# A change to a kernel

A Trainium2 kernel in raw Bass. Each change is traced through the code before it is run; then its result is given, and at the end why.

## The inputs

From the reference program:

~~~python
kernel_name = 'mk_adj_ffn_d4_adj_r2_c92a9f'
~~~

The reference program's inputs, by name, type and shape:

~~~text
x: float32 [2048, 128]
adj: int32 [2048, 2048]
L0_gnn_W: float32 [128, 128]
L0_gnn_b: float32 [128]
L0_ffn_W_in: float32 [128, 644]
L0_ffn_conv_w: float32 [384, 4]
L0_ffn_conv_b: float32 [384]
L0_ffn_dt_bias: float32 [4]
L0_ffn_A_log: float32 [4]
L0_ffn_D: float32 [4]
L0_ffn_norm_w: float32 [256]
L0_ffn_W_out: float32 [256, 128]
L0_ffn_W_lin: float32 [128, 128]
L0_ffn_b_lin: float32 [128]
L1_gnn_W1: float32 [128, 128]
L1_gnn_b1: float32 [128]
L1_gnn_W2: float32 [128, 128]
L1_gnn_b2: float32 [128]
L1_gnn_W3: float32 [128, 128]
L1_gnn_b3: float32 [128]
L1_gnn_a: float32 [2, 128]
L1_ffn_Wg: float32 [128, 8]
L1_ffn_bg: float32 [8]
L1_ffn_W1: float32 [8, 128, 256]
L1_ffn_b1: float32 [8, 256]
L1_ffn_W2: float32 [8, 256, 128]
L1_ffn_b2: float32 [8, 128]
L2_gnn_Wq: float32 [128, 128]
L2_gnn_Wk: float32 [128, 128]
L2_ffn_attention_mask: float32 [8, 1, 1, 2048]
L2_ffn_wr: float32 [128, 1]
L2_ffn_br: float32 [1]
L2_ffn_w1: float32 [128, 512]
L2_ffn_b1: float32 [512]
L2_ffn_w2: float32 [512, 128]
L2_ffn_b2: float32 [128]
L3_gnn_W: float32 [128, 128]
L3_gnn_a: float32 [256, 1]
L3_ffn_Wt: float32 [512, 128]
L3_ffn_bt: float32 [512]
L3_ffn_sl_cvx: float32 [512, 8]
L3_ffn_of_cvx: float32 [512, 8]
L3_ffn_sl_ccv: float32 [512, 8]
L3_ffn_of_ccv: float32 [512, 8]
L3_ffn_alpha: float32 [512]
L3_ffn_Wc: float32 [128, 512]
L3_ffn_bc: float32 [512]
L3_ffn_Wg: float32 [128, 512]
L3_ffn_bg: float32 [512]
L3_ffn_Wd: float32 [512, 128]
L3_ffn_bd: float32 [128]
~~~

## The kernel

This version passes the check below. Parts that the changes do not touch are left out, as marked.

~~~python
import numpy as np
import concourse.bass as bass
from concourse import mybir
from contextlib import ExitStack
F32 = mybir.dt.float32
BF16 = mybir.dt.bfloat16
I32 = mybir.dt.int32
ALU = mybir.AluOpType
ACT = mybir.ActivationFunctionType
AX = mybir.AxisListType.X
P = 128
N = 2048
D = 128
T = N // P
BLK = 512
NB = N // BLK
EPS = 1e-5
DEBUG = 0
LAYERS = 8
DIN, DST, KC, NH, HD = 256, 64, 4, 4, 64
XB = DIN + DST
E1, H1 = 8, 256
HT1 = E1 * H1 // P
H2 = 512
KSEL = N // 2 - 1
FF, PP = 512, 8
FT = FF // P
NEG = -1e30
FILL = -3.0e38
def build(nc, ins, out, dbg):
    with ExitStack() as ctx:
        def sb(name, shape, dt=F32):
            return ctx.enter_context(nc.sbuf_tensor(name, shape, dt))
        def sem(name):
            return ctx.enter_context(nc.semaphore(name))
        ps = ctx.enter_context(nc.psum_tensor("ps", [P, 8, BLK], F32))
        ps_wide = ps[:, :, :].rearrange("p (b k) n -> p b (k n)", b=2)
# ... lines 38 to 41 left out
        ident = sb("ident", [P, P])
        identb = sb("identb", [P, P], BF16)
        ones = sb("ones", [P, P])
        upper = sb("upper", [P, P])
        negtri = sb("negtri", [P, P])
        tri = sb("tri", [P, P])
        tric = sb("tric", [P, P])
        selx = sb("selx", [96, 32], BF16)
        seld = sb("seld", [96, 16], BF16)
        dW = sb("dW", [P, D // 2])
        stats = sb("stats", [P, T, 6])
        mv = sb("mv", [P, T, 2])
        lnv = sb("lnv", [P, 4, T])
        deg = sb("deg", [P, T])
        XT = xnT[:, 4:4 + N]
        W = {}
        def weight(name, shape):
            W[name] = sb("w_" + name, shape)
            return W[name]
# ... lines 61 to 77 left out
        AR = 19300
        W2E_AT = AR - HT1 * D
        arena = sb("arena", [P, AR])
        at = [0]
        def lay(*shape, dt=F32, parts=P, fresh=False, to=None):
            if fresh:
                at[0] = 0
            if to is not None:
                at[0] = to
            size = int(np.prod(shape))
            words = size if dt == F32 else (size + 1) // 2
            v = arena[0:parts, at[0]:at[0] + words]
            at[0] += words
            assert at[0] <= AR, at[0]
            if dt != F32:
                v = v.bitcast(dt)[:, 0:size]
            names = "abcd"[:len(shape)]
            if len(shape) > 1:
                v = v.rearrange(f"p ({' '.join(names)}) -> p {' '.join(names)}", **dict(zip(names, shape)))
            return v
# ... lines 98 to 106 left out
        def in_turn(eng, name, s, ins_):
            steps[name] += 1
            ins_.then_inc(s, 1)
            eng.wait_ge(s, steps[name])
        n_w = [0]
        block = ctx.enter_context(nc.Block())
        def bcast(v, n):
            return v.unsqueeze(len(v.shape)).broadcast_to(list(v.shape) + [n])
# ... lines 115 to 123 left out
        CT = lay(N, parts=DST)
        BT = xn[0:DST, :, :].rearrange("p t d -> p (t d)")
        xdt = lay(2, DIN); xdd = lay(2, DIN)
        rowin = lay(2, NH, P)
        EM = lay(2, NH, P)
# ... lines 129 to 136 left out
        DI = lay(NH, P)
# ... lines 138 to 192 left out
        RE = 6
# ... lines 194 to 212 left out
        h2_ps = sem("h2_ps"); h2_ready = sem("h2_ready"); o2_ps = sem("o2_ps"); o2_read = sem("o2_read")
        GF = 32
        NG = D // GF
        xg = lay(NG, N, dt=BF16, parts=3 * GF, fresh=True)
        xp3 = lay(3, N, dt=BF16)
        res = lay(N)
        Rp = lay(2, N, to=NG * N // 2)
        rowp = lay(2, N)
        sa = lay(2, FT)
        AF = [lay(N), lay(N), lay(N, to=0), lay(N)]
        big = mask[:, :, :].rearrange("p t n -> p (t n)").bitcast(F32)
        acc = big[:, 0:FT * N].rearrange("p (f n) -> p f n", f=FT)
        CL = big[:, FT * N:FT * N + N]; G = big[:, FT * N + N:FT * N + 2 * N]
        cvx = big[:, FT * N + 2 * N:FT * N + 3 * N]; ccv = big[:, FT * N + 3 * N:FT * N + 4 * N]
        xp3_ready = sem("xp3_ready"); xg_in = sem("xg_in"); sel_ready = sem("sel_ready")
        even_ps = sem("even_ps"); diff_ps = sem("diff_ps"); odd_ps = sem("odd_ps")
        diff_done = sem("diff_done"); row_done = sem("row_done"); gain_done = sem("gain_done")
        pair_sum = sem("pair_sum"); pair_rise = sem("pair_rise"); pair_acc = sem("pair_acc")
        acc_step = sem("acc_step")
        z_ready = sem("z_ready"); af_ready = sem("af_ready"); af_used = sem("af_used")
        cl_ps = sem("cl_ps"); cl_ready = sem("cl_ready"); gt_ready = sem("gt_ready")
        sa_ready = sem("sa_ready"); fused_ready = sem("fused_ready"); trop_mix = sem("trop_mix"); f_ps = sem("f_ps")
        ld = []
        def load(eng, dst, src):
            ld.append(1)
            eng.dma_start(dst, src).then_inc(w_loaded, 16)
        small_loads = [
            ("W0T", "W0T"), ("win", "win"), ("woutT", "woutT"), ("wlin", "wlin"), ("W1n", "W1n"), ("W2n", "W2n"),
# ... lines 241 to 246 left out
        N_W = len(small_loads) + len(row_loads) + 1 + 4 + 1 + 1
        def dump(sp, q):
            if DEBUG and q < LAYERS:
                sp.wait_ge(x_ready, q + 1)
                sp.dma_start(dbg[q].rearrange("(t p) d -> p t d", p=P), x[:, :, :]).then_inc(dbg_done, 16)
                sp.wait_ge(dbg_done, 16 * (q + 1))
        @block.sync
        def _(sp):
# ... lines 255 to 279 left out
            if LAYERS > 7:
                sp.wait_ge(xp3_ready, 1)
                for g in range(NG):
                    for k in range(3):
                        sp.dma_start(xg[k:3 * (GF - 1) + k + 1:3, g, :], xp3[g * GF:(g + 1) * GF, k, :]).then_inc(xg_in, 16)
            if LAYERS < 8:
                sp.wait_ge(x_ready, LAYERS)
# ... lines 287 to 294 left out
        def _(pool):
            def pin(i):
                in_turn(pool, "pool", pool_step, i)
# ... lines 298 to 316 left out
            pin(pool.affine_select(out=selx[:], in_=selx[:], compare_op=ALU.is_ge, fill=0.0, base=2,
                                   pattern=[[3, GF]], channel_multiplier=-1))
            pool.tensor_tensor(seld[:], selx[:, 0:GF:2], selx[:, 1:GF:2], ALU.subtract).then_inc(sel_ready, 1)
            pool.memset(xnT[:, 0:4], 0.0).then_inc(consts, 1)
            if LAYERS > 1:
# ... lines 322 to 334 left out
            def max_over_tokens(a):
                pool.wait_ge(a["smax_ready"], 1)
                pool.partition_all_reduce(a["S"], a["smax"], P, bass.bass_isa.ReduceOp.max).then_inc(a["S_ready"], 1)
            if LAYERS > 2:
                max_over_tokens(A1)
            if LAYERS > 6:
                max_over_tokens(A3)
            def tropical():
                A3t = acc[:, FT - 1, :]
                def pair(j, slot, first=False):
                    pool.wait_ge(row_done, j + 1)
                    if first:
                        pool.tensor_tensor(A3t, Rp[:, slot, :], rowp[:, slot, :], ALU.add).then_inc(pair_sum, 1)
                        return
                    pool.tensor_tensor(Rp[:, slot, :], Rp[:, slot, :], rowp[:, slot, :], ALU.add).then_inc(pair_sum, 1)
                    pool.wait_ge(gain_done, j)
                    pool.tensor_tensor(A3t, A3t, Rp[:, 1 - slot, :], ALU.add).then_inc(pair_acc, 1)
                    pool.wait_ge(pair_acc, j)
                    pool.wait_ge(pair_sum, j + 1)
                    pool.tensor_tensor(Rp[:, slot, :], Rp[:, slot, :], A3t, ALU.subtract).then_inc(pair_rise, 1)
                pool.wait_ge(acc_step, FT)
                pair(0, 0, first=True)
                pool.wait_ge(pair_sum, 1)
                pool.memset(Rp[:, 0, :], 0.0).then_inc(pair_rise, 1)
                pair(1, 1)
                with pool.Fori(1, D // 4) as i:
                    for s in range(2):
                        pair(i * 2 + s, s)
                pool.wait_ge(gain_done, D // 2)
                pool.tensor_tensor(A3t, A3t, Rp[:, 1, :], ALU.add).then_inc(pair_acc, 1)
                for f in range(FT):
                    pool.wait_ge(trop_mix, f + 1)
                    pool.wait_ge(gt_ready, NB * (f + 1))
                    pin(pool.tensor_tensor(cvx, cvx, CL, ALU.subtract))
                    pin(pool.tensor_tensor(cvx, cvx, G, ALU.mult))
                    pool.tensor_tensor(acc[:, f, :], cvx, CL, ALU.add).then_inc(fused_ready, 1)
            if LAYERS > 7:
                tropical()
        @block.tensor
        def _(pe):
            mm, tr = pe.matmul, pe.transpose
            def norm_transposes(q):
                for t in range(T):
                    pe.wait_ge(xn_ready, T * q + t + 1)
                    i = tr(ps[:, t // 4, (t % 4) * P:(t % 4 + 1) * P], xn[:, t, :], ident[:])
                    if t % 4 == 3:
                        i.then_inc(xnT_ps, 1)
            def tok(t):
                return XT[:, t * P:(t + 1) * P]
# ... lines 384 to 402 left out
            def mamba():
# ... lines 404 to 411 left out
                for c in range(T):
                    if c >= 2:
                        pe.wait_ge(xs_ready, c - 1)
                    for k in range(KC):
                        mm(ps[:, c % 2, 0:XB], xnT[:, 1 + c * P + k:1 + c * P + k + P], wk[:, k, 0:XB], start=(k == 0), stop=False)
                    mm(ps[:, c % 2, 0:XB], ones[0:1, :], W["convb_row"][:], start=False, stop=True).then_inc(xb_ps, 1)
                    if c >= 2:
                        pe.wait_ge(z_read, c - 1)
# ... lines 420 to 438 left out
                def rows(c):
                    pe.wait_ge(rowin_ready, c + 1)
                    if c >= 2:
                        pe.wait_ge(M_ready, c - 1)
                    for h in range(NH):
                        i = tr(ps[:, c % 2, h * P:(h + 1) * P], rowin[:, c % 2, h, :], ident[:])
                    i.then_inc(row_ps, 1)
                    mm(ps[:, 2 + c % 2, 0:P], BT[:, c * P:(c + 1) * P], CT[:, c * P:(c + 1) * P],
                       start=True, stop=True).then_inc(G_ps, 1)
# ... lines 448 to 544 left out
                def up(u):
                    b, e = units[u]
                    for k in range(2):
                        n = 2 * u + k
                        if n >= 4:
                            pe.wait_ge(h1_ready, n - 3)
                        mm(ps[:, n % 4, :], W["w1e"][:, (2 * e + k) * P:(2 * e + k + 1) * P],
                           XT[:, b * BLK:(b + 1) * BLK], start=True, stop=True).then_inc(h1_ps, 1)
# ... lines 553 to 578 left out
            def cosine():
# ... lines 580 to 587 left out
                for b in range(NB):
                    mm(ps[:, b, :], W["wqT"][:], XT[:, b * BLK:(b + 1) * BLK], start=True, stop=True).then_inc(QT_ps, 1)
                pe.wait_ge(QT_ready, NB)
                for t in range(T):
# ... lines 592 to 599 left out
                def score(n):
                    b, jt = items[n]
                    if n >= 2:
                        pe.wait_ge(sc_exp, n - 1)
                    mm(ps[:, n % 2, :], QT[:, jt * P:(jt + 1) * P], KnT[:, b * BLK:(b + 1) * BLK],
                       start=True, stop=True).then_inc(sc_ps, 1)
                def apply(n):
                    b, jt = items[n]
                    pe.wait_ge(p_ready, n + 1)
                    if jt == 0 and b:
                        pe.wait_ge(a2_read, b)
                    for i in range(4):
                        m = mm(ps[:, 2 + i, 0:D + 1], Er[:, n % RE, i * P:(i + 1) * P], xn1[:, jt, :],
                               start=(jt == 0), stop=(jt == T - 1))
                    m.then_inc(p_used, 1)
# ... lines 615 to 622 left out
            def depths():
# ... lines 624 to 634 left out
                HTILES = H2 // P
                def up(b):
                    for k in range(HTILES):
                        n = b * HTILES + k
                        if n >= 4:
                            pe.wait_ge(h2_ready, n - 3)
                        mm(ps[:, n % 4, :], W["w1m"][:, k * P:(k + 1) * P], XT[:, b * BLK:(b + 1) * BLK],
                           start=True, stop=True).then_inc(h2_ps, 1)
                def down(b):
                    pe.wait_ge(h2_ready, (b + 1) * HTILES)
                    for i in range(4):
                        t = 4 * b + i
                        if t >= 4:
                            pe.wait_ge(o2_read, t - 3)
                        for k in range(HTILES):
                            m = mm(ps[:, 4 + t % 4, 0:D], hT2[:, b % 2, k, i * P:(i + 1) * P], W["w2m"][:, k, :],
                                   start=(k == 0), stop=(k == HTILES - 1))
                        m.then_inc(o2_ps, 1)
# ... lines 653 to 659 left out
            if LAYERS > 6:
                attention(A3, 6, W["WVu3"], D + 2)
            def tropical():
                norm_transposes(7)
                pe.wait_ge(xg_in, 16 * 3 * NG)
                pe.wait_ge(sel_ready, 1)
                def spread(bank, sel, g):
                    for b in range(NB):
                        m = mm(ps[:, bank + b, :], sel.broadcast_to([3 * GF, P]), xg[:, g, b * BLK:(b + 1) * BLK],
                               start=True, stop=True)
                    return m
                for g in range(NG):
                    with pe.Fori(0, GF // 2) as i:
                        j = i + g * (GF // 2)
                        pe.wait_ge(acc_step, j * 6 + (FT + 1 - 3))
                        spread(0, selx[:, bass.ds(i * 2, 1)], g).then_inc(even_ps, 1)
                        pe.wait_ge(acc_step, j * 6 + (FT + 1))
                        spread(4, seld[:, bass.ds(i, 1)], g).then_inc(diff_ps, 1)
                        pe.wait_ge(diff_done, j + 1)
                        spread(4, selx[:, bass.ds(i * 2 + 1, 1)], g).then_inc(odd_ps, 1)
                for f in range(FT):
                    for g, w in enumerate(("Wc", "Wg")):
                        if f:
                            pe.wait_ge(cl_ready if g == 0 else gt_ready, NB * f)
                        elif g == 0:
                            pe.wait_ge(acc_step, 3 * D + FT + 1)
                        for b in range(NB):
                            mm(ps[:, 4 * g + b, :], W[w][:, f * P:(f + 1) * P], XT[:, b * BLK:(b + 1) * BLK],
                               start=True, stop=True).then_inc(cl_ps, 1)
                pe.wait_ge(fused_ready, FT)
                pe.wait_ge(cl_ready, NB * FT)
                pe.wait_ge(gt_ready, NB * FT)
                for t in range(T):
                    if t >= 8:
                        pe.wait_ge(x_ready, 7 + t - 7)
                    for f in range(FT):
                        m = mm(ps[:, t % 8, 0:D], acc[:, f, t * P:(t + 1) * P], W["Wd"][:, f, :], start=(f == 0), stop=(f == FT - 1))
                    m.then_inc(f_ps, 1)
# ... lines 698 to 700 left out
        def _(act):
            A = act.activation
            def ain(i):
                in_turn(act, "act", act_step, i)
            for jt in range(4):
                act.dma_start(stage_adj[:, jt, :], ins["adjT"][jt * P:(jt + 1) * P, :]).then_inc(adj_in[jt], 16)
            def norm(q):
                act.wait_ge(var_ready, q + 1)
                A(lnv[:, 1, :], lnv[:, 0, :], ACT.Sqrt).then_inc(sqrt_ready, 1)
                for b in range(NB):
                    act.wait_ge(xnT_ps, NB * q + b + 1)
                    A(XT[:, b * BLK:(b + 1) * BLK], ps[:, b, :], ACT.Copy).then_inc(xnT_ready, 1)
            norm(0)
            def mamba():
# ... lines 715 to 719 left out
                for c in range(T):
                    act.wait_ge(xb_ps, c + 1)
                    A(xs[:, c, :], ps[:, c % 2, 0:XB], ACT.Silu).then_inc(xs_ready, 1)
                    act.wait_ge(z_ps, c + 1)
                    A(small[:, 0, c * NH:(c + 1) * NH], ps[:, 2 + c % 2, DIN:DIN + NH], ACT.Copy).then_inc(dt_read, 1)
                    A(sz[:, c, :], ps[:, 2 + c % 2, 0:DIN], ACT.Silu).then_inc(z_read, 1)
                for g, dst in enumerate((BT, CT)):
                    for b in range(NB):
                        n = g * NB + b
                        act.wait_ge(bcT_ps, n + 1)
                        A(dst[:, b * BLK:(b + 1) * BLK], ps[0:DST, 4 + n % 4, :], ACT.Silu,
                          bias=W["convb_bc"][:, g:g + 1]).then_inc(bcT_ready, 1)
                A(Aneg, W["alog"][:], ACT.Exp).then_inc(alog_exp, 1)
                act.wait_ge(sp_e_ready, 1)
# ... lines 734 to 748 left out
                for c in range(T):
                    ain(A(yscr[:, 0, :], sz[:, c, :], ACT.Square, accum_out=small[:, 11, c:c + 1]))
                A(small[:, 11, T:2 * T], small[:, 11, 0:T], ACT.Copy).then_inc(sq_done, 1)
                act.wait_ge(yrms_var, 1)
                A(small[:, 11, 2 * T:3 * T], small[:, 11, T:2 * T], ACT.Sqrt).then_inc(yrms_sqrt, 1)
                for c in range(T):
                    act.wait_ge(yT_ps, c + 1)
                    if c >= 2:
                        act.wait_ge(mo_ps, c - 1)
                    A(yT[:, c % 2, :, :].rearrange("p k n -> p (k n)"), ps[:, c % 2, 0:2 * P], ACT.Copy).then_inc(yT_ready, 1)
            if LAYERS > 1:
                mamba()
            def attention(a, q):
                norm(q)
                act.wait_ge(a["arg_ready"], 1)
                A(a["ex"].rearrange("p k h t -> p (k h t)"), a["arg"].rearrange("p k h t -> p (k h t)"), ACT.Exp).then_inc(a["ex_ready"], 1)
                for h in range(a["heads"]):
                    for b in range(NB):
                        act.wait_ge(a["row_ps"], h * NB + b + 1)
                        A(a["row"][h][:, b * BLK:(b + 1) * BLK], ps[:, b, :], ACT.Copy).then_inc(a["row_ready"], 1)
            if LAYERS > 2:
                attention(A1, 2)
            def experts():
                norm(3)
                for b in range(NB):
                    act.wait_ge(emT_ps, b + 1)
                    A(emT[:, b * BLK:(b + 1) * BLK], ps[0:E1, b, :], ACT.Copy).then_inc(emT_ready, 1)
                for u in range(NB * E1):
                    e = u % E1
                    if u >= 4:
                        act.wait_ge(o1_ps, (u - 4) + (u - 4) // E1 + 2)
                    for k in range(2):
                        n = 2 * u + k
                        act.wait_ge(h1_ps, n + 1)
                        A(hT1[:, u % 4, k, :], ps[:, n % 4, :], ACT.Gelu, bias=W["b1c"][:, 2 * e + k:2 * e + k + 1]).then_inc(h1_ready, 1)
            if LAYERS > 3:
                experts()
            def cosine():
                norm(4)
                for b in range(NB):
                    act.wait_ge(QT_ps, b + 1)
                    A(QT[:, b * BLK:(b + 1) * BLK], ps[:, b, :], ACT.Copy).then_inc(QT_ready, 1)
                act.wait_ge(norm_sq, 1)
                A(qs[:, 2:4, :], qs[:, 0:2, :], ACT.Sqrt).then_inc(norm_sqrt, 1)
                for b in range(NB):
                    act.wait_ge(KnT_ps, b + 1)
                    A(KnT[:, b * BLK:(b + 1) * BLK], ps[:, b, :], ACT.Copy).then_inc(KnT_ready, 1)
                for n in range(NB * T):
                    jt = n % T
# ... lines 798 to 803 left out
            def depths():
                norm(5)
                for b in range(NB):
                    act.wait_ge(wrow_ps, b + 1)
                    A(wrow[:, b * BLK:(b + 1) * BLK], ps[:, b, :], ACT.Copy).then_inc(wrow_ready, 1)
                for n in range(NB * (H2 // P)):
                    b, k = divmod(n, H2 // P)
                    act.wait_ge(h2_ps, n + 1)
                    if b >= 2 and k == 0:
                        act.wait_ge(o2_ps, 4 * (b - 1))
                    A(hT2[:, b % 2, k, :], ps[:, n % 4, :], ACT.Gelu_apprx_tanh, bias=W["b1m"][:, k:k + 1]).then_inc(h2_ready, 1)
            if LAYERS > 5:
                depths()
            if LAYERS > 6:
                attention(A3, 6)
                act.wait_ge(elu_ready, 1)
                A(elu_m, elu_m, ACT.Exp).then_inc(elu_exp, 1)
            def tropical():
                norm(7)
                A(sa[:, 0, :], W["alpha"][:], ACT.Sigmoid).then_inc(sa_ready, 1)
                LT = FT - 1
                def pair(j, slot, first=False):
                    act.wait_ge(diff_ps, j + 1)
                    if not first:
                        act.wait_ge(pair_acc, j - 1)
                    A(Rp[:, slot, :], ps_wide[:, 1, :], ACT.Relu, bias=dW[:, bass.ds(j, 1)]).then_inc(diff_done, 1)
                    act.wait_ge(odd_ps, j + 1)
                    if not first:
                        act.wait_ge(pair_sum, j - 1)
                    A(rowp[:, slot, :], ps_wide[:, 1, :], ACT.Identity, bias=W["Wt"][:, LT, bass.ds(j * 2 + 1, 1)]).then_inc(row_done, 1)
                def gain(j, slot):
                    act.wait_ge(pair_rise, j + 1)
                    A(Rp[:, slot, :], Rp[:, slot, :], ACT.Relu).then_inc(gain_done, 1)
                pair(0, 0, first=True)
                pair(1, 1, first=True)
                gain(0, 0)
                with act.Fori(1, D // 4) as i:
                    for s in range(2):
                        pair(i * 2 + s, s)
                        gain(i * 2 + (s - 1), 1 - s)
                gain(D // 2 - 1, 1)
                n = 0
                for f in range(FT):
                    if f:
                        act.wait_ge(fused_ready, f)
                    for b in range(NB):
                        act.wait_ge(cl_ps, 8 * f + b + 1)
                        A(CL[:, b * BLK:(b + 1) * BLK], ps[:, b, :], ACT.Gelu, bias=W["bc"][:, f:f + 1]).then_inc(cl_ready, 1)
                    for b in range(NB):
                        act.wait_ge(cl_ps, 8 * f + NB + b + 1)
                        A(G[:, b * BLK:(b + 1) * BLK], ps[:, 4 + b, :], ACT.Sigmoid, bias=W["bgt"][:, f:f + 1]).then_inc(gt_ready, 1)
                    act.wait_ge(z_ready, f + 1)
                    for sl, of in (("slx", "ofx"), ("slc", "ofc")):
                        for p in range(PP):
                            if n >= 4:
                                act.wait_ge(af_used, n - 3)
                            A(AF[n % 4], acc[:, f, :], ACT.Identity, bias=W[of][:, f, p:p + 1],
                              scale=W[sl][:, f, p:p + 1]).then_inc(af_ready, 1)
                            n += 1
# ... lines 863 to 865 left out
        def _(dve):
            V = nc.vector
            def din(i):
                in_turn(dve, "dve", dve_step, i)
            def newton_rsqrt(v, s, r, tmp):
                din(V.reciprocal(r, s))
                din(V.tensor_tensor(tmp, v, r, ALU.mult))
                din(V.tensor_tensor(tmp, tmp, s, ALU.add))
                din(V.tensor_scalar(tmp, tmp, 0.5, None, ALU.mult))
                din(V.reciprocal(r, tmp))
            def norm(q):
                if DEBUG and q:
                    dve.wait_ge(dbg_done, 16 * q)
                for t in range(T):
                    i = V.bn_stats(stats[:, t, :], x[:, t, :])
                din(i)
                for t in range(T):
                    i = V.bn_aggr(mv[:, t, :], stats[:, t, :])
                din(i)
                V.tensor_scalar(lnv[:, 0, :], mv[:, :, 1], EPS, None, ALU.add).then_inc(var_ready, 1)
                dve.wait_ge(sqrt_ready, q + 1)
                newton_rsqrt(lnv[:, 0, :], lnv[:, 1, :], lnv[:, 2, :], lnv[:, 3, :])
                for t in range(T):
                    V.tensor_scalar(xn[:, t, :], x[:, t, :], mv[:, t, 0:1], lnv[:, 2, t:t + 1], ALU.subtract, ALU.mult).then_inc(xn_ready, 1)
            def split3(hi, mid, lo, src):
                din(V.tensor_copy(hi, src))
                din(V.tensor_tensor(src, src, hi, ALU.subtract))
                din(V.tensor_copy(mid, src))
                din(V.tensor_tensor(lo, src, mid, ALU.subtract))
# ... lines 895 to 907 left out
            for t in range(T):
# ... lines 909 to 913 left out
                i = V.scalar_tensor_tensor(x[:, t, :], R0[:, t % 8, :], rdeg[:, t:t + 1], x[:, t, :], ALU.mult, ALU.add)
                i.then_inc(agg_read if t < T - 1 else x_ready, 1)
            dve.wait_ge(x_ready, 1)
            def mamba():
                norm(1)
                dve.wait_ge(cw_loaded, 16)
                V.tensor_tensor(wk, cwb, W["win"][:, DIN + NH:].unsqueeze(1).broadcast_to([P, KC, DIN + 2 * DST]), ALU.mult).then_inc(wk_ready, 1)
                for h in range(NH):
                    i = V.tensor_scalar(DI[:, h, :], ident[:], W["Dh"][:, h:h + 1], None, ALU.mult)
# ... lines 923 to 925 left out
                def h4(u):
                    return u.rearrange("p (c h) -> p c h", h=NH)
# ... lines 928 to 950 left out
                def rowin_of(c):
                    if c >= 2:
                        dve.wait_ge(row_ps, c - 1)
                    for h in range(NH):
                        i = V.tensor_scalar(rowin[:, c % 2, h, :], negtri[:], small[:, 9, c * NH + h:c * NH + h + 1], None, ALU.add)
                    i.then_inc(rowin_ready, 1)
                rowin_of(0)
                def weigh(c):
                    dve.wait_ge(E_ready, c + 1)
                    dve.wait_ge(G_ps, c + 1)
                    V.tensor_tensor(EM[:, c % 2, :, :], EM[:, c % 2, :, :],
                                    ps[:, 2 + c % 2, 0:P].unsqueeze(1).broadcast_to([P, NH, P]), ALU.mult).then_inc(M_ready, 1)
# ... lines 963 to 1022 left out
                def values(h):
                    Fv, XP = a["Fv"], a["XP"][h]
                    for k in range(2):
                        V.tensor_tensor(Fv[:, :, k, 0:dh], VS[:, :, h * dh:(h + 1) * dh], bcast(ex[:, k, h, :], dh), ALU.mult)
                        i = V.tensor_copy(Fv[:, :, k, dh:w1], ex[:, k, h, :].unsqueeze(2))
                    din(i)
                    din(V.tensor_copy(XP[:, :, :, 0, :], Fv))
                    din(V.tensor_tensor(Fv, Fv, XP[:, :, :, 0, :], ALU.subtract))
                    din(V.tensor_copy(XP[:, :, :, 1, :], Fv))
                    V.tensor_tensor(XP[:, :, :, 2, :], Fv, XP[:, :, :, 1, :], ALU.subtract).then_inc(a["xp_ready"], 1)
                    dve.wait_ge(a["xp_ready"], h + 1)
                values(0)
                def masks(k, jt):
                    h, b = divmod(k, NB)
                    n = k * T + jt
                    if jt == 0:
                        dve.wait_ge(a["row_ready"], NB * h + b + 1)
                    if n >= ring:
                        dve.wait_ge(a["m_used"], n - ring + 1)
                    mk = mask[:, jt, b * BLK:(b + 1) * BLK]
                    din(V.scalar_tensor_tensor(a["M1"][:, n % ring, :], a["row"][h][:, b * BLK:(b + 1) * BLK],
                                               a["thr"][:, h, jt:jt + 1], mk, ALU.is_ge, ALU.mult))
                    V.tensor_tensor(a["M2"][:, n % ring, :], mk, a["M1"][:, n % ring, :], ALU.subtract).then_inc(a["m_ready"], 1)
# ... lines 1046 to 1082 left out
            def experts():
# ... lines 1084 to 1099 left out
                for u in range(NB * E1):
# ... lines 1101 to 1112 left out
                    m.then_inc(o1_read if u < NB * E1 - 1 else x_ready, 1)
                    dve.wait_ge(*((o1_read, n) if u < NB * E1 - 1 else (x_ready, 4)))
            if LAYERS > 3:
                experts()
            def cosine():
# ... lines 1118 to 1141 left out
                def evacuate(b):
                    dve.wait_ge(p_used, T * (b + 1))
                    for i in range(4):
                        m = V.reciprocal(ab[:, 2, 4 * b + i:4 * b + i + 1], ps[:, 2 + i, D:D + 1])
                    din(m)
                    din(V.tensor_tensor(ab[:, 2, 4 * b:4 * b + 4], ab[:, 2, 4 * b:4 * b + 4], ab[:, 0, 4 * b:4 * b + 4], ALU.mult))
                    for i in range(4):
                        t = 4 * b + i
                        m = V.scalar_tensor_tensor(x[:, t, :], ps[:, 2 + i, 0:D], ab[:, 2, t:t + 1], x[:, t, :], ALU.mult, ALU.add)
                    m.then_inc(a2_read if b < NB - 1 else x_ready, 1)
                for n in range(NB * T):
                    b, jt = divmod(n, T)
                    dve.wait_ge(sc_exp, n + 1)
                    V.tensor_tensor(Er[:, n % RE, :], Er[:, n % RE, :], mask[:, jt, b * BLK:(b + 1) * BLK], ALU.mult).then_inc(p_ready, 1)
                    if jt == 1 and b:
                        evacuate(b - 1)
# ... lines 1158 to 1161 left out
            def depths():
# ... lines 1163 to 1181 left out
                for t in range(T):
                    dve.wait_ge(o2_ps, t + 1)
                    din(V.tensor_tensor(junk[:, 0:D], ps[:, 4 + t % 4, 0:D], W["b2m"][:], ALU.add))
                    V.scalar_tensor_tensor(x[:, t, :], junk[:, 0:D], sw[:, t:t + 1], x[:, t, :], ALU.mult,
                                           ALU.add).then_inc(o2_read if t < T - 1 else x_ready, 1)
                    if t < T - 1:
                        dve.wait_ge(o2_read, t + 1)
# ... lines 1189 to 1191 left out
            def elu():
                V.tensor_scalar(elu_m, h3, 0.0, None, ALU.min).then_inc(elu_ready, 1)
                din(V.scalar_tensor_tensor(x[:, :, :], h3, 0.0, x[:, :, :], ALU.max, ALU.add))
                dve.wait_ge(elu_exp, 1)
                V.scalar_tensor_tensor(x[:, :, :], elu_m, -1.0, x[:, :, :], ALU.add, ALU.add).then_inc(x_ready, 1)
                dve.wait_ge(x_ready, 7)
            if LAYERS > 6:
                attention(A3, 6, D + 2)
                elu()
            def tropical():
                norm(7)
                for f in range(FT):
                    V.memset(acc[:, f, :], FILL).then_inc(acc_step, 1)
                dve.wait_ge(xn_ready, 8 * T)
                V.tensor_tensor(x[:, :, :], x[:, :, :], W["bd"][:].unsqueeze(1).broadcast_to([P, T, D]),
                                ALU.add).then_inc(acc_step, 1)
                dve.wait_ge(acc_step, FT + 1)
                dve.wait_ge(xnT_ready, 8 * NB)
                din(V.tensor_copy(xp3[:, 0, :], XT))
                din(V.tensor_tensor(res, XT, xp3[:, 0, :], ALU.subtract))
                din(V.tensor_copy(xp3[:, 1, :], res))
                V.tensor_tensor(dW[:], W["Wt"][:, FT - 1, 0:D:2], W["Wt"][:, FT - 1, 1:D:2], ALU.subtract)
                V.tensor_tensor(xp3[:, 2, :], res, xp3[:, 1, :], ALU.subtract).then_inc(xp3_ready, 1)
                with dve.Fori(0, D // 2) as i:
                    for s in range(2):
                        dve.wait_ge(row_done if s else even_ps, i + 1)
                        for f in range(FT - 1):
                            dve.wait_ge(acc_step, i * 6 + (3 * s + f + 1 + FT + 1 - 3))
                            V.scalar_tensor_tensor(acc[:, f, :], ps_wide[:, s, :], W["Wt"][:, f, bass.ds(i * 2 + s, 1)],
                                                   acc[:, f, :], ALU.add, ALU.max).then_inc(acc_step, 1)
                dve.wait_ge(acc_step, 3 * D + FT + 1)
                dve.wait_ge(sa_ready, 1)
                din(V.tensor_scalar(sa[:, 1, :], sa[:, 0, :], -1.0, 1.0, ALU.mult, ALU.add))
                n = 0
                for f in range(FT):
                    if f == FT - 1:
                        dve.wait_ge(pair_acc, D // 2)
                    V.tensor_scalar(acc[:, f, :], acc[:, f, :], W["bt"][:, f:f + 1], None, ALU.add).then_inc(z_ready, 1)
                for f in range(FT):
                    for dst, op in ((cvx, ALU.max), (ccv, ALU.min)):
                        if f and op == ALU.max:
                            dve.wait_ge(fused_ready, f)
                        for p in range(1, PP):
                            dve.wait_ge(af_ready, n + 2 if p == 1 else n + 1)
                            if p == 1:
                                V.tensor_tensor(dst, AF[n % 4], AF[(n + 1) % 4], op).then_inc(af_used, 2)
                                n += 2
                            else:
                                V.tensor_tensor(dst, dst, AF[n % 4], op).then_inc(af_used, 1)
                                n += 1
                            dve.wait_ge(af_used, n)
                    din(V.tensor_scalar(cvx, cvx, sa[:, 0, f:f + 1], None, ALU.mult))
                    V.scalar_tensor_tensor(cvx, ccv, sa[:, 1, f:f + 1], cvx, ALU.mult, ALU.add).then_inc(trop_mix, 1)
                for t in range(T):
                    dve.wait_ge(f_ps, t + 1)
                    V.tensor_tensor(x[:, t, :], x[:, t, :], ps[:, t % 8, 0:D], ALU.add).then_inc(x_ready, 1)
            if LAYERS > 7:
                tropical()
def layout(i):
    def tiles(w):
        return w.reshape(-1, P, w.shape[-1]).transpose(1, 0, 2)
    def cols(v):
        return v.reshape(-1, P).T
    win = i["L0_ffn_W_in"]
# ... lines 1256 to 1273 left out
        "Wt": tiles(i["L3_ffn_Wt"]), "bt": cols(i["L3_ffn_bt"]),
# ... lines 1275 to 1279 left out
def kernel(**inputs):
# ... lines 1281 to 1284 left out
    for name, a in layout({k: np.asarray(v) for k, v in inputs.items()}).items():
        a = np.ascontiguousarray(a)
        arrays[f"in_{name}"] = a
        aps[name] = nc.dram_tensor(f"in_{name}", a.shape, mybir.dt.from_np(a.dtype), kind="ExternalInput").ap()
    out = nc.dram_tensor("out_dram", (N, D), F32, kind="ExternalOutput").ap()
    dbg = nc.dram_tensor("dbg_dram", (8, N, D), F32, kind="ExternalOutput").ap() if DEBUG else None
# ... lines 1291 to 1294 left out
~~~

## The check

Each version is built for the chip and then run in the instruction-level simulator with its race detector on. The run must end, and the outputs must be finite and agree with the reference within bounds. A version can fail by a data race, a semaphore race, a deadlock, NaN or inf, wrong values, a read of memory that it has not written, or a refusal by the build. The simulator fills memory that was never written with NaN and refuses most reads of bytes that still belong to an earlier tile.

## Change 1, to the kernel above

~~~diff
--- before.py
+++ after.py
@@ -48,7 +48,7 @@
         tric = sb("tric", [P, P])
         selx = sb("selx", [96, 32], BF16)
         seld = sb("seld", [96, 16], BF16)
-        dW = sb("dW", [P, D // 2])
+        rise = sb("rise", [P, D // 2, FT]); bias = sb("bias", [P, 2, FT])
         stats = sb("stats", [P, T, 6])
         mv = sb("mv", [P, T, 2])
         lnv = sb("lnv", [P, 4, T])
@@ -216,19 +216,21 @@
         xg = lay(NG, N, dt=BF16, parts=3 * GF, fresh=True)
         xp3 = lay(3, N, dt=BF16)
         res = lay(N)
-        Rp = lay(2, N, to=NG * N // 2)
-        rowp = lay(2, N)
+        rise_m = lay(N + BLK * 2, to=NG * N // 2)
+        rise0 = lay(N)
+        rise1 = lay(2, N)
+        oddc = lay(2, N)
         sa = lay(2, FT)
-        AF = [lay(N), lay(N), lay(N, to=0), lay(N)]
+        AF = [lay(N, to=0), lay(N), lay(N), lay(N)]
         big = mask[:, :, :].rearrange("p t n -> p (t n)").bitcast(F32)
         acc = big[:, 0:FT * N].rearrange("p (f n) -> p f n", f=FT)
         CL = big[:, FT * N:FT * N + N]; G = big[:, FT * N + N:FT * N + 2 * N]
         cvx = big[:, FT * N + 2 * N:FT * N + 3 * N]; ccv = big[:, FT * N + 3 * N:FT * N + 4 * N]
-        xp3_ready = sem("xp3_ready"); xg_in = sem("xg_in"); sel_ready = sem("sel_ready")
-        even_ps = sem("even_ps"); diff_ps = sem("diff_ps"); odd_ps = sem("odd_ps")
-        diff_done = sem("diff_done"); row_done = sem("row_done"); gain_done = sem("gain_done")
-        pair_sum = sem("pair_sum"); pair_rise = sem("pair_rise"); pair_acc = sem("pair_acc")
-        acc_step = sem("acc_step")
+        xp3_ready = sem("xp3_ready"); xg_in = sem("xg_in"); sel_ready = sem("sel_ready"); rise_table = sem("rise_table")
+        bias_ready = sem("bias_ready"); fill_done = sem("fill_done"); bd_added = sem("bd_added")
+        diff_ps = sem("diff_ps"); odd_ps = sem("odd_ps"); even_ps = sem("even_ps"); pair_ps = sem("pair_ps")
+        odd_copied = sem("odd_copied"); rise_pe = sem("rise_pe"); rise_pool = sem("rise_pool"); sum_ready = sem("sum_ready")
+        single_step = sem("single_step"); pair_step = sem("pair_step"); sum_step = sem("sum_step")
         z_ready = sem("z_ready"); af_ready = sem("af_ready"); af_used = sem("af_used")
         cl_ps = sem("cl_ps"); cl_ready = sem("cl_ready"); gt_ready = sem("gt_ready")
         sa_ready = sem("sa_ready"); fused_ready = sem("fused_ready"); trop_mix = sem("trop_mix"); f_ps = sem("f_ps")
@@ -340,28 +342,14 @@
             if LAYERS > 6:
                 max_over_tokens(A3)
             def tropical():
-                A3t = acc[:, FT - 1, :]
-                def pair(j, slot, first=False):
-                    pool.wait_ge(row_done, j + 1)
-                    if first:
-                        pool.tensor_tensor(A3t, Rp[:, slot, :], rowp[:, slot, :], ALU.add).then_inc(pair_sum, 1)
-                        return
-                    pool.tensor_tensor(Rp[:, slot, :], Rp[:, slot, :], rowp[:, slot, :], ALU.add).then_inc(pair_sum, 1)
-                    pool.wait_ge(gain_done, j)
-                    pool.tensor_tensor(A3t, A3t, Rp[:, 1 - slot, :], ALU.add).then_inc(pair_acc, 1)
-                    pool.wait_ge(pair_acc, j)
-                    pool.wait_ge(pair_sum, j + 1)
-                    pool.tensor_tensor(Rp[:, slot, :], Rp[:, slot, :], A3t, ALU.subtract).then_inc(pair_rise, 1)
-                pool.wait_ge(acc_step, FT)
-                pair(0, 0, first=True)
-                pool.wait_ge(pair_sum, 1)
-                pool.memset(Rp[:, 0, :], 0.0).then_inc(pair_rise, 1)
-                pair(1, 1)
-                with pool.Fori(1, D // 4) as i:
+                def pair(j, slot):
+                    pool.wait_ge(rise_pool, j * 2 + 1)
+                    pool.tensor_tensor(rise0, rise0, oddc[:, slot, :], ALU.add).then_inc(sum_ready, 1)
+                    pool.wait_ge(rise_pool, j * 2 + 2)
+                    pool.tensor_tensor(rise1[:, slot, :], rise1[:, slot, :], oddc[:, slot, :], ALU.add).then_inc(sum_ready, 1)
+                with pool.Fori(0, D // 4) as i:
                     for s in range(2):
                         pair(i * 2 + s, s)
-                pool.wait_ge(gain_done, D // 2)
-                pool.tensor_tensor(A3t, A3t, Rp[:, 1, :], ALU.add).then_inc(pair_acc, 1)
                 for f in range(FT):
                     pool.wait_ge(trop_mix, f + 1)
                     pool.wait_ge(gt_ready, NB * (f + 1))
@@ -663,26 +651,54 @@
                 norm_transposes(7)
                 pe.wait_ge(xg_in, 16 * 3 * NG)
                 pe.wait_ge(sel_ready, 1)
-                def spread(bank, sel, g):
-                    for b in range(NB):
-                        m = mm(ps[:, bank + b, :], sel.broadcast_to([3 * GF, P]), xg[:, g, b * BLK:(b + 1) * BLK],
-                               start=True, stop=True)
+                def spread(bank, sel, g, half, stop=True):
+                    for b in range(2):
+                        c = half * 2 + b
+                        m = mm(ps[:, bank + b, :], sel.broadcast_to([3 * GF, P]), xg[:, g, c * BLK:(c + 1) * BLK],
+                               start=True, stop=stop)
                     return m
+                def add(bank, src):
+                    for b in range(2):
+                        m = mm(ps[:, bank + b, :], ident[:], src[:, b * BLK:(b + 1) * BLK], start=False, stop=True)
+                    return m
+                def pair(j, i, g, first=False):
+                    even, odd, diff = selx[:, bass.ds(i * 2, 1)], selx[:, bass.ds(i * 2 + 1, 1)], seld[:, bass.ds(i, 1)]
+                    if not first:
+                        pe.wait_ge(pair_step, j * 3 - 1)
+                    spread(4, odd, g, 0).then_inc(odd_ps, 1)
+                    if not first:
+                        pe.wait_ge(pair_step, j * 3)
+                    spread(6, odd, g, 1).then_inc(odd_ps, 1)
+                    if not first:
+                        pe.wait_ge(rise_pool, j * 2)
+                    spread(0, diff, g, 0).then_inc(diff_ps, 1)
+                    spread(2, diff, g, 1).then_inc(diff_ps, 1)
+                    pe.wait_ge(odd_copied, j * 2 + 1)
+                    spread(4, even, g, 0).then_inc(even_ps, 1)
+                    pe.wait_ge(odd_copied, j * 2 + 2)
+                    spread(6, odd, g, 0, stop=False)
+                    pe.wait_ge(rise_pe, j * 3 + 1)
+                    add(6, rise_m[:, 0:N // 2]).then_inc(pair_ps, 1)
+                    pe.wait_ge(single_step, j * 2 + 1)
+                    spread(4, odd, g, 1, stop=False)
+                    pe.wait_ge(rise_pe, j * 3 + 2)
+                    add(4, rise_m[:, N // 2:N]).then_inc(pair_ps, 1)
+                    pe.wait_ge(pair_step, j * 3 + 1)
+                    spread(6, odd, g, 1, stop=False)
+                    pe.wait_ge(rise_pe, j * 3 + 3)
+                    add(6, rise_m[:, N:]).then_inc(pair_ps, 1)
                 for g in range(NG):
-                    with pe.Fori(0, GF // 2) as i:
-                        j = i + g * (GF // 2)
-                        pe.wait_ge(acc_step, j * 6 + (FT + 1 - 3))
-                        spread(0, selx[:, bass.ds(i * 2, 1)], g).then_inc(even_ps, 1)
-                        pe.wait_ge(acc_step, j * 6 + (FT + 1))
-                        spread(4, seld[:, bass.ds(i, 1)], g).then_inc(diff_ps, 1)
-                        pe.wait_ge(diff_done, j + 1)
-                        spread(4, selx[:, bass.ds(i * 2 + 1, 1)], g).then_inc(odd_ps, 1)
+                    if g == 0:
+                        pair(0, 0, 0, first=True)
+                    with pe.Fori(int(g == 0), GF // 2) as i:
+                        pair(i + g * (GF // 2), i, g)
                 for f in range(FT):
                     for g, w in enumerate(("Wc", "Wg")):
                         if f:
                             pe.wait_ge(cl_ready if g == 0 else gt_ready, NB * f)
                         elif g == 0:
-                            pe.wait_ge(acc_step, 3 * D + FT + 1)
+                            pe.wait_ge(pair_step, 3 * D // 2)
+                            pe.wait_ge(rise_pool, D)
                         for b in range(NB):
                             mm(ps[:, 4 * g + b, :], W[w][:, f * P:(f + 1) * P], XT[:, b * BLK:(b + 1) * BLK],
                                start=True, stop=True).then_inc(cl_ps, 1)
@@ -821,27 +837,31 @@
             def tropical():
                 norm(7)
                 A(sa[:, 0, :], W["alpha"][:], ACT.Sigmoid).then_inc(sa_ready, 1)
-                LT = FT - 1
+                act.wait_ge(rise_table, 1)
                 def pair(j, slot, first=False):
-                    act.wait_ge(diff_ps, j + 1)
+                    A(bias[:, slot, :], rise[:, bass.ds(j, 1), :].rearrange("p o k -> p (o k)"), ACT.Copy).then_inc(bias_ready, 1)
                     if not first:
-                        act.wait_ge(pair_acc, j - 1)
-                    A(Rp[:, slot, :], ps_wide[:, 1, :], ACT.Relu, bias=dW[:, bass.ds(j, 1)]).then_inc(diff_done, 1)
-                    act.wait_ge(odd_ps, j + 1)
+                        act.wait_ge(sum_ready, j * 2 - 2)
+                    for n in range(2):
+                        h = slice(n * N // 2, (n + 1) * N // 2)
+                        act.wait_ge(odd_ps, j * 2 + (n + 1))
+                        A(oddc[:, slot, h], ps_wide[:, 1, h], ACT.Copy).then_inc(odd_copied, 1)
+                    act.wait_ge(bias_ready, j + 1)
+                    for n, (f, half) in enumerate(((2, 0), (2, 1), (3, 1))):
+                        if n < 2:
+                            act.wait_ge(diff_ps, j * 2 + (n + 1))
+                        A(rise_m[:, n * N // 2:(n + 1) * N // 2], ps_wide[:, 0, half * N // 2:(half + 1) * N // 2], ACT.Relu,
+                          bias=bias[:, slot, f:f + 1]).then_inc(rise_pe, 1)
                     if not first:
-                        act.wait_ge(pair_sum, j - 1)
-                    A(rowp[:, slot, :], ps_wide[:, 1, :], ACT.Identity, bias=W["Wt"][:, LT, bass.ds(j * 2 + 1, 1)]).then_inc(row_done, 1)
-                def gain(j, slot):
-                    act.wait_ge(pair_rise, j + 1)
-                    A(Rp[:, slot, :], Rp[:, slot, :], ACT.Relu).then_inc(gain_done, 1)
+                        act.wait_ge(sum_step, j * 2 - 1)
+                    A(rise0, ps_wide[:, 0, :], ACT.Relu, bias=bias[:, slot, 0:1]).then_inc(rise_pool, 1)
+                    A(rise1[:, slot, :], ps_wide[:, 0, :], ACT.Relu, bias=bias[:, slot, 1:2]).then_inc(rise_pool, 1)
                 pair(0, 0, first=True)
+                act.wait_ge(sum_step, 1)
                 pair(1, 1, first=True)
-                gain(0, 0)
                 with act.Fori(1, D // 4) as i:
                     for s in range(2):
                         pair(i * 2 + s, s)
-                        gain(i * 2 + (s - 1), 1 - s)
-                gain(D // 2 - 1, 1)
                 n = 0
                 for f in range(FT):
                     if f:
@@ -1201,31 +1221,64 @@
             def tropical():
                 norm(7)
                 for f in range(FT):
-                    V.memset(acc[:, f, :], FILL).then_inc(acc_step, 1)
+                    V.memset(acc[:, f, :], FILL).then_inc(fill_done, 1)
                 dve.wait_ge(xn_ready, 8 * T)
                 V.tensor_tensor(x[:, :, :], x[:, :, :], W["bd"][:].unsqueeze(1).broadcast_to([P, T, D]),
-                                ALU.add).then_inc(acc_step, 1)
-                dve.wait_ge(acc_step, FT + 1)
+                                ALU.add).then_inc(bd_added, 1)
+                dve.wait_ge(fill_done, FT)
                 dve.wait_ge(xnT_ready, 8 * NB)
                 din(V.tensor_copy(xp3[:, 0, :], XT))
                 din(V.tensor_tensor(res, XT, xp3[:, 0, :], ALU.subtract))
                 din(V.tensor_copy(xp3[:, 1, :], res))
-                V.tensor_tensor(dW[:], W["Wt"][:, FT - 1, 0:D:2], W["Wt"][:, FT - 1, 1:D:2], ALU.subtract)
+                V.tensor_tensor(rise[:].rearrange("p j f -> p f j"), W["Wt"][:, :, 0:D:2], W["Wt"][:, :, 1:D:2],
+                                ALU.subtract).then_inc(rise_table, 1)
                 V.tensor_tensor(xp3[:, 2, :], res, xp3[:, 1, :], ALU.subtract).then_inc(xp3_ready, 1)
-                with dve.Fori(0, D // 2) as i:
+                lo, hi = slice(0, N // 2), slice(N // 2, N)
+                def step(f, cols, src, feature):
+                    return V.scalar_tensor_tensor(acc[:, f, cols], src, W["Wt"][:, f, bass.ds(feature, 1)],
+                                                  acc[:, f, cols], ALU.add, ALU.max)
+                def last_sum(j, slot, f, second=False):
+                    dve.wait_ge(sum_ready, j * 2 + (f + 1))
+                    if second:
+                        dve.wait_ge(sum_step, j * 2 + (f - 1))
+                    step(f, slice(0, N), rise1[:, slot, :] if f else rise0, j * 2 + 1).then_inc(sum_step, 1)
+                def pair(j, slot, first=0):
+                    dve.wait_ge(even_ps, j + 1)
+                    if first != 1:
+                        dve.wait_ge(single_step, j * 2)
+                    step(3, lo, ps_wide[:, 1, lo], j * 2).then_inc(single_step, 1)
+                    if first != 1:
+                        last_sum(j - 1, 1 - slot, 0, second=first != 2)
+                    dve.wait_ge(pair_ps, j * 3 + 1)
+                    if first != 1:
+                        dve.wait_ge(pair_step, j * 3 - 2)
+                    step(2, lo, ps_wide[:, 1, hi], j * 2 + 1).then_inc(pair_step, 1)
+                    dve.wait_ge(single_step, j * 2 + 1)
+                    step(3, lo, oddc[:, slot, lo], j * 2 + 1).then_inc(single_step, 1)
+                    dve.wait_ge(pair_ps, j * 3 + 2)
+                    if first != 1:
+                        dve.wait_ge(pair_step, j * 3 - 1)
+                    step(2, hi, ps_wide[:, 1, lo], j * 2 + 1).then_inc(pair_step, 1)
+                    dve.wait_ge(pair_ps, j * 3 + 3)
+                    if first != 1:
+                        dve.wait_ge(pair_step, j * 3)
+                    step(3, hi, ps_wide[:, 1, hi], j * 2 + 1).then_inc(pair_step, 1)
+                    if first != 1:
+                        last_sum(j - 1, 1 - slot, 1, second=first != 2)
+                pair(0, 0, first=1)
+                pair(1, 1, first=2)
+                with dve.Fori(1, D // 4) as i:
                     for s in range(2):
-                        dve.wait_ge(row_done if s else even_ps, i + 1)
-                        for f in range(FT - 1):
-                            dve.wait_ge(acc_step, i * 6 + (3 * s + f + 1 + FT + 1 - 3))
-                            V.scalar_tensor_tensor(acc[:, f, :], ps_wide[:, s, :], W["Wt"][:, f, bass.ds(i * 2 + s, 1)],
-                                                   acc[:, f, :], ALU.add, ALU.max).then_inc(acc_step, 1)
-                dve.wait_ge(acc_step, 3 * D + FT + 1)
+                        pair(i * 2 + s, s)
+                for f in range(2):
+                    last_sum(D // 2 - 1, 1, f, second=True)
+                dve.wait_ge(sum_step, D)
+                dve.wait_ge(pair_step, 3 * D // 2)
+                dve.wait_ge(single_step, D)
                 dve.wait_ge(sa_ready, 1)
                 din(V.tensor_scalar(sa[:, 1, :], sa[:, 0, :], -1.0, 1.0, ALU.mult, ALU.add))
                 n = 0
                 for f in range(FT):
-                    if f == FT - 1:
-                        dve.wait_ge(pair_acc, D // 2)
                     V.tensor_scalar(acc[:, f, :], acc[:, f, :], W["bt"][:, f:f + 1], None, ALU.add).then_inc(z_ready, 1)
                 for f in range(FT):
                     for dst, op in ((cvx, ALU.max), (ccv, ALU.min)):
~~~

### Trace

1. The diff, hunk by hunk.
 - `dW` [P, 64] is replaced by `rise` [P, 64, 4] and `bias` [P, 2, 4]. That is 1056 bytes against 256 per partition.
 - Arena: `rise_m`, `rise0`, `rise1` and `oddc` replace `Rp` and `rowp`; `sa` and `AF` move.
 - Semaphores: ten are removed and fifteen take their place.
 - Pool `tropical`: it now only adds `oddc` into `rise0` and `rise1`, and signals `sum_ready`.
 - PE `tropical`: half-width `spread`, a new `add` through `ident`, and a per-pair schedule over banks 0-7.
 - ACT `tropical`: it copies the bias and `oddc`, writes three `rise_m` segments, then `rise0` and `rise1`. Pairs 0 and 1 are peeled, with a wait on `sum_step` between them.
 - DVE `tropical`: `rise` is built, `step`, `last_sum` and `pair` are added, and pairs 0 and 1 are peeled.

2. Arena words. `xg` is 0-4096, `xp3` 4096-7168 and `res` 7168-9216. `rise_m` (3072 words) is 4096-7168, `rise0` 7168-9216, `rise1` 9216-13312, `oddc` 13312-17408 and `sa` 17408-17416, all under 19300. `AF` covers 0-8192. Can `rise_m` destroy `xp3` while the DMAs read it? ACT writes it after `diff_ps`, and PE reaches that only after `pe.wait_ge(xg_in, 16 * 3 * NG)`, which is 192, the full count. Can `AF` destroy `xg`, `rise_m` or `rise0`? Its first write follows `cl_ps` (PE waits `pair_step` 192) and `z_ready` (after DVE waits `sum_step` 128). Both are closed by those waits. The SBUF total cannot be formed from the printed lines, and the growth is 800 bytes.

3. `rise` and `x`. `rise` is written as [P, 4, 64] from `Wt` even minus odd, and ACT waits `rise_table` before reading it. Nobody waits on `bd_added`. The later `din(V.tensor_copy(xp3[:, 0, :], XT))` waits for a later instruction of the same FIFO engine. The code already relies on this, for instance with `din(i)` on only the last `bn_stats`. The addition to `x` at the end is far behind. No fault is found here.

4. Arithmetic. For a pair, max(xe+We, xo+Wo) = relu(xe-xo+We-Wo) + xo + Wo. Feature tiles 0 and 1 take `rise0`/`rise1` plus `oddc`. Tile 2 takes segments 0 and 1 on PE. Tile 3 high takes segment 2, and tile 3 low takes two single steps. Every tile and half is covered once, and the feature index `j * 2 + 1` matches the odd weight.

5. PSUM on a middle trip, j = 10. Banks 4-5 are rewritten after `pair_step` 29, the `step(2, hi, ...)` read of pair 9. Banks 6-7 wait for 30, which is `step(3, hi, ...)`. Banks 0-3 wait for `rise_pool` 20, the last ACT read of pair 9. The even spread into 4-5 waits for `odd_copied` 21, and the odd spread into 6-7 waits for 22. The third spread(4) waits for `single_step` 21 and the third group waits for `pair_step` 31. Each reuse has its reader's wait. The open `stop=False` groups lie in different banks from the other writes, so by the Trainium skill's zero-region rule (the whole bank on the written quadrants) no `start` clears another group's bits.

6. SBUF reuse on the same trip. `rise_m` is rewritten after `diff_ps` 21, which PE issues behind the adds of pair 9. The Trainium skill says matmuls start and complete in program order, so those reads are over. `oddc` slot 0 waits `sum_ready` 18, the last Pool read of pair 8; DVE's read of it is covered through `odd_ps` 21, which needed `pair_step` 29. `rise0` waits `sum_step` 19, which is `last_sum(9, ..., 0)`. These are closed.

7. First trip, j = 0. PE spreads odd into 4-7 and diff into 0-3. ACT copies the bias, then `oddc` (`odd_copied` 2), then three segments (`rise_pe` 3), then `rise0` and `rise1` (`rise_pool` 2). PE sends even (`even_ps` 1) and the groups. DVE with `first=1` does no `last_sum`; it finishes with `single_step` 2 and `pair_step` 3. Pool reaches `sum_ready` 2. So after pair 0, `sum_step` is 0.

8. Second trip, j = 1. ACT is at
 `pair(0, 0, first=True)` / `act.wait_ge(sum_step, 1)` / `pair(1, 1, first=True)`.
 Who raises `sum_step` to 1? Only `last_sum` increments it, and its first call is in DVE `pair(1, 1, first=2)`. There the order is `dve.wait_ge(even_ps, j + 1)`, that is 2, then `dve.wait_ge(single_step, j * 2)`, then the `step(3, lo, ...)` on the even value, and only then `last_sum(j - 1, 1 - slot, 0, ...)`.
 Who raises `even_ps` to 2? PE `pair` at j = 1 does so, after `pe.wait_ge(odd_copied, j * 2 + 1)`, that is 3.
 Who raises `odd_copied` to 3? ACT does, in the first copy of `pair(1, 1, first=True)`, which stands behind `act.wait_ge(sum_step, 1)` on its own queue.

9. Could the cycle be opened elsewhere? `odd_copied` stands at 2 after pair 0, `even_ps` has one increment per PE pair, and no other engine increments either. PE has `rise_pool` 2 and passes its diff spreads, then stops at `odd_copied` 3. Pool stops at `rise_pool` 3. DVE stops at `even_ps` 2 and ACT at `sum_step` 1. The sequences are in order on each engine, so the order of the waits is fixed. Nothing releases it.

10. Does the loop have the same cycle? For j = 2, ACT waits `sum_step` 2j-1 = 3 only before `rise0`, after both `odd_copied` increments and the `rise_pe` ones. Then `even_ps` 3 is sent and DVE reaches `last_sum(1, ..., 0)`. That order is sound. The peeled pair 1 differs because its wait for 1 stands in front of the whole pair rather than before the `rise0` write.

11. Remaining places. The end counts agree: `sum_step` 128, `pair_step` 192, `single_step` 128 and `rise_pool` 128. The `add` operands are fp32 `ident` and `rise_m` in SBUF, with a 512-column output per bank, so they are legal. Pool touches only SBUF. The unseen lines (parts of mamba, attention, cosine and others) do not bear on this.

12. Weighing. No earlier race or build refusal shows in the printed lines. The wait cycle ACT `sum_step` → DVE `even_ps` → PE `odd_copied` → ACT is met on every schedule at pair 1, so the forecast is that the run stops there with four engines waiting.

Verdict before the run: it deadlocks (chance of passing: 3 in 100).

### Result

The version deadlocked.

~~~text
DeadlockException: Deadlock detected!
simulate(): machine quiescent with 9 timeline(s) still parked — deadlock:
  Core 0: PE waits for ACT, ACT waits for DVE, DVE waits for PE.
  The program has branches, so an instruction said to be still to come may never run.
  Core 0: PE is stuck at I-9496 (FusedRegOps, just before kernel.py:657): odd_copied (Sem238) is 2 and must be >= 3. ACT I-5833 (Activation, kernel.py:848) would add 1, but comes 1 instruction after I-5831, where ACT is stuck; 5 more instructions would add to it.
  Core 0: ACT is stuck at I-5831 (Activation, kernel.py:842): sum_step (Sem244) is 0 and must be >= 1. DVE I-9076 (TensorScalarPtr, kernel.py:1238) would add 1, but comes 2 instructions after I-9073, where DVE is stuck; 7 more instructions would add to it.
  Core 0: DVE is stuck at I-9073 (EventSemaphore, just before kernel.py:1238): even_ps (Sem236) is 1 and must be >= 2. PE I-4649 (Matmult, kernel.py:657) would add 1, but comes 2 instructions after I-9496, where PE is stuck; 3 more instructions would add to it.
  Core 0: PL is stuck at I-308 (TensorTensor, kernel.py:347): rise_pool (Sem240) is 2 and must be >= 3. ACT I-5842 (Activation, kernel.py:857) would add 1, but comes 7 instructions after I-5831, where ACT is stuck; 5 more instructions would add to it.
  Core 0: SP is stuck at I
~~~

## Trying a fix

Steps 8 and 9 found this cycle: ACT wants `sum_step` 1, DVE `even_ps` 2, PE `odd_copied` 3; Pool's `rise_pool` 3 only follows. This repair keeps the guard for `rise0` but places it after pair 1's `oddc` copies, as step 10 describes for the loop.

~~~diff
--- before.py
+++ after.py
@@ -853,11 +853,10 @@
                         A(rise_m[:, n * N // 2:(n + 1) * N // 2], ps_wide[:, 0, half * N // 2:(half + 1) * N // 2], ACT.Relu,
                           bias=bias[:, slot, f:f + 1]).then_inc(rise_pe, 1)
-                    if not first:
+                    if first != 1:
                         act.wait_ge(sum_step, j * 2 - 1)
                     A(rise0, ps_wide[:, 0, :], ACT.Relu, bias=bias[:, slot, 0:1]).then_inc(rise_pool, 1)
                     A(rise1[:, slot, :], ps_wide[:, 0, :], ACT.Relu, bias=bias[:, slot, 1:2]).then_inc(rise_pool, 1)
-                pair(0, 0, first=True)
-                act.wait_ge(sum_step, 1)
-                pair(1, 1, first=True)
+                pair(0, 0, first=1)
+                pair(1, 1, first=2)
                 with act.Fori(1, D // 4) as i:
                     for s in range(2):
~~~

In pair 1 ACT now raises `odd_copied` to 3 and 4 and fills `rise_m` before it waits for `sum_step` 1. PE can send `even_ps` 2, and DVE reaches `last_sum(0, 0, 0)`, whose `sum_ready` 1 already stands. The wait still protects `rise0`, and no count changes. What remains is a second fault in code the stopped run never reached, such as the loops or the mixed bf16 and fp32 groups; the printed counts agree, so a pass is likely. Chance of passing: 90 in 100.

The patched version passed the check.

The run confirms the repair: pairs 0 and 1 and the loops end with right values (the patched version was not run on a chip). It cures the fault and gives up nothing of the change: the same wait for 1 moves to the `rise0` write. The forecast counts the "mixed bf16 and fp32 groups" as never reached. In fact, PE had issued pair 0's before it stopped in pair 1. It counts "the loops" as never reached too, but PE stopped inside its first loop, at pair 1, and Pool inside its own; the pair loops of ACT and DVE were not reached.

## Why change 1 failed

The rule comes from the code: a wait on an in-order queue must not precede an instruction that its signal depends on. Before the change the peeled pair 1 wrote slot 1 of `Rp` and `rowp`, while pair 0 used slot 0, so it needed no reuse wait. The single `rise0` needs one.

A chip would hang as well (not run): the waits cannot be satisfied, which the Trainium skill's page on debugging hangs lists as a cause.

The trace in hindsight. Step 8 decided it, with step 7's values, and step 9's Pool wait holds too.

Step 1 is false in "ten are removed and fifteen take their place": `even_ps`, `diff_ps` and `odd_ps` survive, so seven names go and twelve are new. Its words on Pool, "it now only adds", hold for the pair part alone: the loop over `FT` that mixes `cvx`, `CL` and `G` stays in Pool `tropical`.

Step 12 is false in "with four engines waiting": the message also names SP, and counts 9 parked timelines.

Step 10's finding that the loop is sound agrees with the patched version, which keeps that loop order and passed. The trace named no second fault, and the run showed none.

To carry over. For each wait on an in-order queue, trace whether its signal depends, also through other engines, on anything later on that same queue. If it does, move the wait behind that instruction and still before the write it protects, or remove that dependence or, as with two slots, the need for the wait. Peeling a pipelined loop's first pairs by hand is one place where the order is easily lost; the loop body shows a sound one.
